# A change to a kernel

A Trainium2 kernel in Tile for eight cores. Each change is traced through the code before it is run; then its result is given, and at the end why.

## The inputs

From the reference program:

~~~python
kernel_name = 'mk_adj_resnorm_d2_adj_r2_90cfc2'
~~~

The reference program's inputs, by name, type and shape, before any split over the cores:

~~~text
x: bfloat16 [4096, 128]
adj: bfloat16 [4096, 4096]
L0_gnn_x2: bfloat16 [4096, 128]
L0_gnn_eps1: bfloat16 [1]
L0_gnn_eps2: bfloat16 [1]
L0_gnn_W1: bfloat16 [3, 128, 128]
L0_gnn_b1: bfloat16 [3, 128]
L0_gnn_W2: bfloat16 [3, 128, 128]
L0_gnn_b2: bfloat16 [3, 128]
L0_gnn_Wm: bfloat16 [128, 256]
L0_gnn_bm: bfloat16 [128]
L1_gnn_gcn_w: bfloat16 [128, 128]
L1_gnn_gcn_b: bfloat16 [128]
L1_gnn_ln_g: bfloat16 [128]
L1_gnn_ln_b: bfloat16 [128]
L1_gnn_w_in: bfloat16 [128, 512]
L1_gnn_conv_w: bfloat16 [256, 4]
L1_gnn_conv_b: bfloat16 [256]
L1_gnn_w_xp: bfloat16 [256, 40]
L1_gnn_w_dt: bfloat16 [8, 256]
L1_gnn_b_dt: bfloat16 [256]
L1_gnn_A_log: bfloat16 [256, 16]
L1_gnn_D_skip: bfloat16 [256]
L1_gnn_w_out: bfloat16 [256, 128]
~~~

## The kernel

This version passes the check below.

~~~python
from contextlib import ExitStack
import concourse.bass as bass
from concourse import mybir
from concourse.masks import make_identity
BF = mybir.dt.bfloat16
F32 = mybir.dt.float32
AF = mybir.ActivationFunctionType
ALU = mybir.AluOpType
GROUP = [list(range(8))]
N = 4096
KB = 32
NS = 2
W = 259
OD, EV = 2, 131
EPS = 1e-5
def input_shard_spec():
    return {}
def kernel(tc, ins, outs):
    nc = tc.nc
    out = outs[0]
    pid_s = nc.sync.partition_id()
    pid_v = nc.vector.partition_id()
    pid_g = nc.gpsimd.partition_id()
    ET = mybir.EngineType
    with (
        tc.tile_pool(name="cst", bufs=1) as cst,
        tc.tile_pool(name="big", bufs=1) as big,
        tc.tile_pool(name="wk", bufs=2) as wk,
        tc.tile_pool(name="ps", bufs=1, space=bass.MemoryType.PSUM) as ps,
        ExitStack() as late,
        tc.manual_schedule(engines={ET.PE, ET.Activation, ET.DVE, ET.Pool, ET.SP}),
    ):
        early = ExitStack()
        st1 = early.enter_context(tc.tile_pool(name="st1", bufs=1))
        ps1 = early.enter_context(tc.tile_pool(name="ps1", bufs=1, space=bass.MemoryType.PSUM))
        def mm(o, l, r, st=True, sp=True):
            nc.tensor.matmul(o, l, r, start=st, stop=sp)
        nc.scalar.preload_act_table_set("natural_log_exp_and_others")
        adj = ins["adj"]
        adj_v = adj[:, :].rearrange("(b p two) k -> b two p k", p=128, two=2)
        adj_n = [st1.tile([128, N], BF, name="adjn", bufs=4) for _ in range(2 * NS)]
        def load_adj(i, pieces):
            w = N // pieces
            for c in range(pieces):
                nc.sync.dma_start(
                    out=adj_n[i][:, c * w:(c + 1) * w],
                    in_=adj_v[bass.ds(pid_s + (i // 2) * 8, 1), i % 2, :, c * w:(c + 1) * w].rearrange("u p k -> (u p) k"),
                )
        xk = st1.tile([128, 16, 2, 128], BF, name="xk")
        x2k = st1.tile([128, 16, 2, 128], BF, name="x2k")
        halo = st1.tile([6, N], BF, name="halo")
        def load_x(t, name):
            v = ins[name][:, :].rearrange("(b p two) f -> p b two f", p=128, two=2)
            for c in range(2):
                nc.sync.dma_start(out=t[:, 8 * c:8 * c + 8], in_=v[:, 8 * c:8 * c + 8])
        load_adj(0, 4)
        load_x(xk, "x")
        load_adj(1, 4)
        load_x(x2k, "L0_gnn_x2")
        load_adj(2, 2)
        load_adj(3, 2)
        wrap = nc.sync.snap((pid_s * 256 + (N - 3)) % N)
        nc.sync.dma_start(out=halo[0:3, :], in_=adj[bass.ds(wrap, 3), :])
        nc.sync.dma_start(out=halo[3:6, :], in_=adj[bass.ds(pid_s * 256 + 2045, 3), :])
        ident = cst.tile([128, 128], BF, name="ident")
        make_identity(nc, ident[:])
        gd = nc.gpsimd.dma_start
        w_nat = cst.tile([128, 8, 128], BF, name="w_nat")
        for t, name in enumerate(("L0_gnn_W1", "L0_gnn_W2")):
            gd(out=w_nat[:, 3 * t:3 * t + 3, :], in_=ins[name][:, :, :].rearrange("l o f -> o l f"))
        gd(out=w_nat[:, 6:8, :], in_=ins["L0_gnn_Wm"][:, :].rearrange("o (t f) -> o t f", t=2))
        bcol_b = cst.tile([128, 9], BF, name="bcol_b")
        for t, name in enumerate(("L0_gnn_eps1", "L0_gnn_eps2")):
            gd(out=bcol_b[:, 6 + t:7 + t], in_=ins[name][:].rearrange("(u o) -> u o", u=1).to_broadcast([128, 1]))
        for t, name in enumerate(("L0_gnn_b1", "L0_gnn_b2")):
            gd(out=bcol_b[:, 3 * t:3 * t + 3], in_=ins[name][:, :].rearrange("l o -> o l"))
        bm_b = cst.tile([128, 128], BF, name="bm_b")
        gd(out=bm_b[:], in_=ins["L0_gnn_bm"][:].rearrange("(u o) -> u o", u=1).to_broadcast([128, 128]))
        gd(out=bcol_b[:, 8:9], in_=ins["L1_gnn_gcn_b"][:].rearrange("(p o) -> p o", o=1))
        OFF_CB, OFF_DT = 0, 256
        brow = cst.tile([128, 512], BF, name="brow")
        nc.vector.memset(brow[:], 0.0)
        w_xp = cst.tile([128, 2, 40], BF, name="w_xp")
        gd(out=w_xp[:], in_=ins["L1_gnn_w_xp"][:, :].rearrange("(a p) k -> p a k", p=128))
        w_in = cst.tile([128, 512], BF, name="w_in")
        gd(out=w_in[:], in_=ins["L1_gnn_w_in"][:, :])
        def late_weights():
            gd(out=cw_b[:], in_=ins["L1_gnn_conv_w"][:, :].rearrange("(a p) k -> p a k", p=128))
            gd(out=w_dt[:], in_=ins["L1_gnn_w_dt"][:, :])
            alog_v = ins["L1_gnn_A_log"][:, :].rearrange("(a c h d) n -> c (d n) a h", a=2, c=8, h=2)
            for a in range(2):
                gd(out=alog_b[:, 2 * a:2 * a + 2], in_=alog_v[bass.ds(pid_g, 1), :, a, :].rearrange("u p h -> (u p) h"))
            for o, name in ((OFF_CB, "L1_gnn_conv_b"), (OFF_DT, "L1_gnn_b_dt")):
                gd(out=brow[0:1, o:o + 256], in_=ins[name][:].rearrange("(u o) -> u o", u=1))
            gd(out=gcn_w[:], in_=ins["L1_gnn_gcn_w"][:, :])
            for t, name in enumerate(("L1_gnn_ln_g", "L1_gnn_ln_b")):
                gd(out=lng_b[:, t:t + 1], in_=ins[name][:].rearrange("(p o) -> p o", o=1))
            gd(out=dsk_b[:], in_=ins["L1_gnn_D_skip"][:].rearrange("(a p) -> p a", p=128))
            gd(out=w_out[:], in_=ins["L1_gnn_w_out"][:, :].rearrange("(a p) o -> p a o", p=128))
        cw_b = cst.tile([128, 2, 4], BF, name="cw_b")
        w_dt = cst.tile([8, 256], BF, name="w_dt")
        alog_b = cst.tile([128, 4], BF, name="alog_b")
        gcn_w = cst.tile([128, 128], BF, name="gcn_w")
        lng_b = cst.tile([128, 2], BF, name="lng_b")
        dsk_b = cst.tile([128, 2], BF, name="dsk_b")
        w_out = cst.tile([128, 2, 128], BF, name="w_out")
        ones = cst.tile([128, 256], BF, name="ones")
        nc.vector.memset(ones[:], 1.0)
        mean_m = cst.tile([128, 128], BF, name="mean_m")
        nc.vector.memset(mean_m[:], 1.0 / 128)
        eighth = cst.tile([128, 128], BF, name="eighth")
        nc.vector.memset(eighth[:], 0.125)
        epsc = cst.tile([128, 1], F32, name="epsc")
        nc.vector.memset(epsc[:], EPS)
        c40 = cst.tile([128, 1], F32, name="c40")
        nc.vector.memset(c40[:], 40.0)
        hmask = cst.tile([128, 8], F32, name="hmask")
        nc.vector.memset(hmask[:], 1.0)
        nc.vector.memset(hmask[:, 0:1], 0.0)
        states = [cst.tile([128, 2 + NS * 1024], BF, name=f"state{q}") for q in range(4)]
        for q in range(4):
            nc.vector.memset(states[q][:, 0:2], 0.0)
        cas = [cst.tile([128, 514], BF, name=f"cas{i}") for i in range(4)]
        for c in cas:
            nc.vector.memset(c[:, 0:1], 0.0)
            nc.vector.memset(c[:, 513:514], 0.0)
        xs_dt = [cst.tile([128, 8, 128], BF, name=f"xsdt{j}") for j in range(NS)]
        for t in xs_dt:
            nc.vector.memset(t[64:128].rearrange("p r m -> p (r m)"), 0.0)
        xs_du = [cst.tile([32, 8, 256], BF, name=f"xsdu{j}") for j in range(NS)]
        bcs = [cst.tile([128, 4, 8, 128], BF, name=f"bcs{j}") for j in range(NS)]
        hm = cst.tile([128, 1], F32, name="hm")
        cen_m = cst.tile([128, 128], BF, name="cen_m")
        w_t = cst.tile([128, 8, 128], BF, name="w_t")
        bcol = cst.tile([128, 9], F32, name="bcol")
        xb = cst.tile([128, NS, 2, 128], BF, name="xb")
        def setup_l0():
            nc.vector.tensor_copy(hm[:], hmask[:, bass.ds(pid_v, 1)])
            nc.vector.tensor_tensor(cen_m[:], ident[:], mean_m[:], ALU.subtract)
            pt = ps.tile([128, 8, 128], BF, name="pt", tag="c", bufs=2)
            for i in range(8):
                nc.tensor.transpose(pt[:, i, :], w_nat[:, i, :], ident[:])
            nc.scalar.copy(w_t[:], pt[:])
        def setup_cols():
            nc.vector.tensor_copy(bcol[:], bcol_b[:])
            nc.vector.tensor_scalar(bcol[:, 6:8], bcol[:, 6:8], 2.0, None, ALU.add)
        def setup_res():
            for j in range(NS):
                nc.vector.tensor_tensor(
                    xb[:, j], xk[:, bass.ds(pid_v + 8 * j, 1)].rearrange("p u two f -> p (u two) f"),
                    bm_b[:].unsqueeze(1).to_broadcast([128, 2, 128]), ALU.add)
        e0 = cst.tile([128, 4, 128], BF, name="e0")
        e1 = cst.tile([128, 4, 128], BF, name="e1")
        es = cst.tile([128, 4, 128], BF, name="es")
        rsel = cst.tile([128, 2, 4, 128], BF, name="rsel")
        a_sc = cst.tile([128, 4], F32, name="a_sc")
        hbias = cst.tile([128, 1], F32, name="hbias")
        lnb_m = cst.tile([128, W], BF, name="lnb_m")
        lng = cst.tile([128, 2], F32, name="lng")
        dsk = cst.tile([128, 2], F32, name="dsk")
        cw = cst.tile([128, 2, 4], F32, name="cw")
        diag = cst.tile([128, 4, 2, 128], BF, name="diag")
        w_k = cst.tile([128, 4, 2, 128], BF, name="w_k")
        xdt_t = cst.tile([8, 2, 128], BF, name="xdt_t")
        w_c = cst.tile([128, 2, 256], BF, name="w_c")
        w_bc = cst.tile([128, 2, 2, 128], BF, name="w_bc")
        def setup_bc():
            for t in range(2):
                for a in range(2):
                    nc.gpsimd.tensor_copy(
                        w_bc[:, a, t, :].rearrange("p (d n) -> p d n", n=16),
                        w_xp[:, a, 8 + 16 * t:24 + 16 * t].unsqueeze(1).to_broadcast([128, 8, 16]),
                    )
        def setup_sel():
            for t, e in ((0, e0), (1, e1)):
                nc.gpsimd.tensor_copy(
                    e[:].rearrange("p (a h) (d n) -> p a (h d) n", a=2, n=16),
                    ident[:, 0:64].rearrange("p (a e c) -> p e a c", a=2, e=2)[:, t].unsqueeze(3).to_broadcast([128, 2, 16, 16]),
                )
            nc.gpsimd.tensor_add(es[:], e0[:], e1[:])
        def setup_diag():
            nc.gpsimd.tensor_copy(cw[:], cw_b[:])
            for k in range(4):
                for a in range(2):
                    nc.gpsimd.tensor_scalar(diag[:, k, a, :], ident[:], cw[:, a, k:k + 1], 0.0, ALU.mult, ALU.add)
        def setup_wk(k):
            pk = ps.tile([128, 2, 128], F32, name="pk", tag="c", bufs=2)
            for a in range(2):
                mm(pk[:, a, :], ones[:, 0:128], diag[:, k, a, :])
            nc.vector.tensor_tensor(w_k[:, k, :, :], pk[:], w_in[:, 0:256].rearrange("p (a c) -> p a c", a=2), ALU.mult)
        def setup_wc1():
            pt = ps.tile([8, 2, 128], BF, name="pt8", tag="c", bufs=2)
            for a in range(2):
                nc.tensor.transpose(pt[:, a, :], w_xp[:, a, 0:8], ident[:])
            nc.vector.tensor_copy(xdt_t[:], pt[:])
        def setup_wc2():
            pk = ps.tile([128, 2, 256], F32, name="pk2", tag="c", bufs=2)
            for a in range(2):
                mm(pk[:, a, :], xdt_t[:, a, :], w_dt[:])
            nc.scalar.copy(w_c[:], pk[:])
        def setup_rsel(t):
            pt = ps.tile([128, 4, 128], BF, name="pt", tag="c", bufs=2)
            for q in range(4):
                nc.tensor.transpose(pt[:, q, :], (e0, e1)[t][:, q, :], ident[:])
            nc.scalar.copy(rsel[:, t, :, :], pt[:])
        def setup_a():
            nc.scalar.activation(a_sc[:], alog_b[:], AF.Exp)
            nc.vector.tensor_scalar(a_sc[:], a_sc[:], -1.0, None, ALU.mult)
            nc.vector.tensor_copy(lng[:], lng_b[:])
            nc.vector.tensor_copy(dsk[:], dsk_b[:])
            nc.vector.tensor_scalar(hbias[:], hm[:], 1e30, -1e30, ALU.mult, ALU.add)
            nc.vector.scalar_tensor_tensor(hbias[:], bcol[:, 8:9], hm[:], hbias[:], ALU.mult, ALU.add)
            nc.vector.tensor_copy(lnb_m[:], lng_b[:, 1:2].to_broadcast([128, W]))
            nc.vector.tensor_scalar(lnb_m[:, 0:OD], lnb_m[:, 0:OD], hm[:], None, ALU.mult)
            nc.vector.tensor_scalar(lnb_m[:, EV - 1:EV], lnb_m[:, EV - 1:EV], hm[:], None, ALU.mult)
        adj_t = big.tile([128, KB, NS * W], BF, name="adj_t")
        x_new = cst.tile([128, NS, 2, 128], BF, name="x_new")
        x_all = big.tile([128, 16, 2, 128], BF, name="x_all")
        g_ps = [ps.tile([128, W], F32, name=f"g{j}", tag=f"g{j}") for j in range(NS)]
        axs = [ps1.tile([128, 2, 128], F32, name="ax", tag="ax", bufs=2) for i in range(4)]
        def layer_norm(srcs, dsts):
            n = len(srcs)
            mv = wk.tile([128, n, 2], F32, name="mv")
            for i, src in enumerate(srcs):
                st = wk.tile([128, 6], F32, name="st")
                nc.vector.bn_stats(st[:], src)
                nc.vector.bn_aggr(mv[:, i, :], st[:])
            yield
            lv = wk.tile([128, n, 1], F32, name="lv")
            nc.scalar.activation(lv[:], mv[:, :, 1:2], AF.Ln, bias=epsc[:])
            nc.scalar.activation(lv[:], lv[:], AF.Exp, scale=-0.5)
            yield
            for i in range(n):
                nc.vector.tensor_scalar(dsts[i], srcs[i], mv[:, i, 0:1], lv[:, i, :], ALU.subtract, ALU.mult)
        def l1_products(i, j, r0=0, r1=8):
            for r in range(r0, r1):
                b, two = (i // 2) * 8 + r, i % 2
                mm(g_ps[j][:], x_all[:, b, two, :], adj_t[:, 2 * b + two, j * W:(j + 1) * W], i == 0 and r == 0, i == 3 and r == 7)
        def tcol(i):
            return (i // 2) * W + (EV, OD)[i % 2]
        def tr(i, b):
            pt = ps.tile([128, 8, 128], BF, name="pt", tag="t", bufs=2)
            for k in range(8):
                kb = b * 8 + k
                src = adj_n[i][:, (kb // 2) * 256:(kb // 2 + 1) * 256].rearrange("p (m two) -> p two m", two=2)[:, kb % 2, :]
                nc.tensor.transpose(pt[:, k, :], src, ident[:])
            dst = adj_t[:, b * 8:(b + 1) * 8, tcol(i):tcol(i) + 128]
            if b % 2:
                nc.scalar.copy(dst, pt[:])
            else:
                nc.vector.tensor_copy(dst, pt[:])
        def prod(i, g):
            t = g // 4
            for kb in range((g % 4) * 8, (g % 4) * 8 + 8):
                mm(axs[i][:, t, :], (xk, x2k)[t][:, kb // 2, kb % 2, :], adj_t[:, kb, tcol(i):tcol(i) + 128], kb == 0, kb == KB - 1)
        def l0_chain(i):
            j, two = i // 2, i % 2
            hs = []
            for t in range(2):
                h = wk.tile([128, 128], BF, name=f"h{t}", bufs=3)
                if t == 0:
                    nc.scalar.mul(h[:], axs[i][:, t, :], bcol[:, 6:7])
                else:
                    nc.vector.tensor_scalar(h[:], axs[i][:, t, :], bcol[:, 7:8], None, ALU.mult)
                hs.append(h)
            yield
            for l in range(3):
                for t in range(2):
                    pl = ps.tile([128, 128], F32, name="pl", tag="c", bufs=2)
                    mm(pl[:], w_t[:, 3 * t + l, :], hs[t][:])
                    h = wk.tile([128, 128], BF, name=f"h{t}", bufs=3)
                    if t == 0:
                        nc.scalar.activation(h[:], pl[:], AF.Relu, bias=bcol[:, 3 * t + l:3 * t + l + 1])
                    else:
                        nc.vector.tensor_scalar(h[:], pl[:], bcol[:, 3 * t + l:3 * t + l + 1], 0.0, ALU.add, ALU.max)
                    hs[t] = h
                yield
            pl = ps.tile([128, 128], F32, name="pl", tag="c", bufs=2)
            mm(pl[:], ident[:], xb[:, j, two, :], True, False)
            for t in range(2):
                mm(pl[:], hs[t][:], w_t[:, 6 + t, :], False, t == 1)
            yield from layer_norm([pl[:]], [x_new[:, j, two, :]])
            dst = x_all[:, j * 8:(j + 1) * 8, two, :]
            with tc.collective(replica_groups=GROUP, shared_outs=[dst], sems=1) as cc:
                (sem,) = cc.sems
                inc = cc.remote_dma_broadcast_einops(dst, x_new[:, j, two, :], remote_sem=sem, repeat="R p f -> S p R f")
                cc.wait_inc(sem, inc, acquire=[dst])
            yield
        def halo_cols():
            pt = ps.tile([128, KB, 6], BF, name="pth", tag="t", bufs=2)
            for kb in range(KB):
                src = halo[:, (kb // 2) * 256:(kb // 2 + 1) * 256].rearrange("p (m two) -> p two m", two=2)[:, kb % 2, :]
                nc.tensor.transpose(pt[:, kb, :], src, ident[0:6, 0:6])
            for j in range(NS):
                nc.vector.tensor_copy(adj_t[:, :, j * W:j * W + 1], pt[:, :, 3 * j:3 * j + 1])
                nc.vector.tensor_copy(adj_t[:, :, j * W + 1:j * W + 2], pt[:, :, 3 * j + 2:3 * j + 3])
                nc.vector.tensor_copy(adj_t[:, :, j * W + EV - 1:j * W + EV], pt[:, :, 3 * j + 1:3 * j + 2])
        late_weights()
        setup_sel()
        setup_bc()
        setup_diag()
        for b in range(4):
            tr(0, b)
        setup_l0()
        for g in range(4):
            prod(0, g)
        tr(1, 0)
        tr(1, 1)
        prod(1, 0)
        tr(1, 2)
        prod(1, 1)
        tr(1, 3)
        prod(1, 2)
        prod(1, 3)
        for g in range(4, 8):
            prod(0, g)
        setup_cols()
        c0, c1, c2, c3 = (l0_chain(i) for i in range(4))
        next(c0)
        for g in range(4):
            prod(1, 4 + g)
            tr(2, g)
            next(c0)
            if g == 1:
                setup_res()
        next(c1)
        prod(2, 0)
        next(c0)
        prod(2, 1)
        tr(3, 0)
        next(c1)
        next(c0)
        prod(2, 2)
        tr(3, 1)
        next(c1)
        prod(2, 3)
        prod(2, 4)
        tr(3, 2)
        next(c1)
        prod(2, 5)
        tr(3, 3)
        next(c1)
        prod(2, 6)
        next(c1)
        prod(2, 7)
        next(c1)
        next(c2)
        halo_cols()
        prod(3, 0)
        prod(3, 1)
        next(c2)
        prod(3, 2)
        next(c2)
        prod(3, 3)
        next(c2)
        prod(3, 4)
        next(c2)
        prod(3, 5)
        next(c2)
        prod(3, 6)
        next(c2)
        prod(3, 7)
        next(c3)
        l1_products(0, 0, 0, 4)
        next(c3)
        l1_products(0, 0, 4, 8)
        next(c3)
        l1_products(0, 1, 0, 4)
        next(c3)
        l1_products(0, 1, 4, 8)
        next(c3)
        l1_products(1, 0, 0, 4)
        next(c3)
        l1_products(1, 0, 4, 8)
        next(c3)
        l1_products(1, 1)
        for k in range(4):
            setup_wk(k)
        setup_wc1()
        setup_a()
        l1_products(2, 0)
        setup_wc2()
        l1_products(3, 0)
        early.close()
        sc = late.enter_context(tc.tile_pool(name="sc", bufs=2, reuse_waits="tile"))
        ps2 = late.enter_context(tc.tile_pool(name="ps2", bufs=1, space=bass.MemoryType.PSUM, reuse_waits="tile"))
        zg = cst.tile([128, NS, 2, 2, 128], BF, name="zg")
        skip = cst.tile([128, NS, 2, 2, 128], BF, name="skip")
        kept = {}
        def own(t):
            return bass.AP(t[:].tensor, t[:, OD:OD + 1].offset, [t[:].ap[0], [EV - OD, 2], [1, 128]])
        def chain(j):
            def pst(shape, name, tag=None):
                return ps.tile(shape, F32, name=name, tag=tag or ("c", "t")[j], bufs=1 if tag else 2)
            gt = wk.tile([128, W], BF, name="gt")
            nc.scalar.copy(gt[:], g_ps[j][:])
            yield
            ph = pst([128, W], "ph")
            mm(ph[:], gcn_w[:], gt[:])
            hr = wk.tile([128, W], BF, name="hr")
            if j == 0:
                for c0, c1 in ((0, OD), (EV - 1, EV)):
                    nc.vector.tensor_scalar(hr[:, c0:c1], ph[:, c0:c1], hbias[:], 0.0, ALU.add, ALU.max)
                nc.scalar.activation(own(hr), own(ph), AF.Relu, bias=bcol[:, 8:9])
            else:
                nc.scalar.activation(hr[:], ph[:], AF.Relu, bias=bcol[:, 8:9])
            yield
            pc = pst([128, W], "pc")
            mm(pc[:], cen_m[:], hr[:])
            sq = wk.tile([128, W], BF, name="sq")
            nc.scalar.activation(sq[:], pc[:], AF.Square)
            yield
            pv = pst([128, W], "pv")
            mm(pv[:], mean_m[:], sq[:])
            rs = wk.tile([128, W], F32, name="rsw")
            nc.scalar.activation(rs[:], pv[:], AF.Ln, bias=epsc[:])
            nc.scalar.activation(rs[:], rs[:], AF.Exp, scale=-0.5)
            yield
            hn = wk.tile([128, W], BF, name="hn")
            nc.vector.tensor_tensor(hn[:], pc[:], rs[:], ALU.mult)
            h = wk.tile([128, W], BF, name="hln")
            if j == 0:
                nc.vector.scalar_tensor_tensor(h[:], hn[:], lng[:, 0:1], lnb_m[:], ALU.mult, ALU.add)
            else:
                nc.vector.tensor_scalar(h[:], hn[:], lng[:, 0:1], lng[:, 1:2], ALU.mult, ALU.add)
            yield
            taps = ((OD - 2, EV - 1, OD - 1, EV), (EV - 1, OD - 1, EV, OD))
            ev = wk.tile([128, 2, 256], F32, name="ev")
            u = wk.tile([128, 2, 2, 128], BF, name="u")
            uf = u[:].rearrange("p a e m -> p a (e m)")
            pxs = []
            for a in range(2):
                px = pst([128, 2, 128], "px")
                pxf = px[:].rearrange("p e m -> p (e m)")
                mm(pxf, brow[:, OFF_CB + a * 128:OFF_CB + (a + 1) * 128], ones[:, 0:256], True, False)
                for e in range(2):
                    for k in range(4):
                        mm(px[:, e, :], w_k[:, k, a, :], h[:, taps[e][k]:taps[e][k] + 128], False, e == 1 and k == 3)
                nc.vector.tensor_scalar(ev[:, a, :], pxf, -40.0, None, ALU.max)
                pxs.append(pxf)
            yield
            for a in range(2):
                nc.scalar.activation(ev[:, a, :], ev[:, a, :], AF.Exp, scale=-1.0)
            for a in range(2):
                nc.scalar.activation(ev[:, a, :], ev[:, a, :], AF.Ln, bias=1.0)
            for a in range(2):
                nc.scalar.activation(ev[:, a, :], ev[:, a, :], AF.Exp, scale=-1.0)
                nc.vector.tensor_tensor(uf[:, a, :], pxs[a], ev[:, a, :], ALU.mult)
            yield
            pd = pst([128, 2, 256], "pd")
            pbc = pst([128, 2, 256], "pbc")
            for o in range(2):
                mm(pd[:, o, :], brow[:, OFF_DT + o * 128:OFF_DT + (o + 1) * 128], ones[:, 0:256], True, False)
                for a in range(2):
                    mm(pd[:, o, :], w_c[:, a, o * 128:(o + 1) * 128], uf[:, a, :], False, a == 1)
            for t in range(2):
                for a in range(2):
                    mm(pbc[:, t, :], w_bc[:, a, t, :], uf[:, a, :], a == 0, a == 1)
            bcb = wk.tile([128, 4, 128], BF, name="bcb")
            nc.vector.tensor_copy(bcb[:], pbc[:].rearrange("p t (e m) -> p (t e) m", e=2))
            yield
            av = wk.tile([128, 2, 256], F32, name="av")
            nc.scalar.activation(av[:], pd[:], AF.Abs)
            nc.scalar.activation(av[:], av[:], AF.Exp, scale=-1.0)
            nc.scalar.activation(av[:], av[:], AF.Ln, bias=1.0)
            sdt = wk.tile([128, 2, 2, 128], BF, name="sdt")
            nc.vector.scalar_tensor_tensor(sdt[:].rearrange("p a e m -> p a (e m)"), pd[:], 0.0, av[:], ALU.max, ALU.add)
            sdu = wk.tile([128, 2, 2, 128], BF, name="sdu")
            nc.vector.tensor_tensor(sdu[:], sdt[:], u[:], ALU.mult)
            kept[j] = (h, u, bcb, sdu, sdt)
            yield
        def exchange(j):
            h, u, bcb, sdu, sdt = kept[j]
            dt_d, du_d, bc_d = xs_dt[j][0:64, :, :], xs_du[j][:], bcs[j][:]
            with tc.collective(replica_groups=GROUP, shared_outs=[dt_d, du_d, bc_d], sems=3) as cc:
                s0, s1, s2 = cc.sems
                inc_b = cc.remote_dma_broadcast_einops(bc_d, bcb[:], remote_sem=s2, repeat="R p g m -> S p g R m")
                inc_t = cc.remote_dma_broadcast_einops(
                    dt_d, sdt[:].rearrange("p a e m -> p (a e) m"), remote_sem=s0,
                    rearrange="R (S c) g m -> S (g c) R m", sizes=dict(S=8))
                inc_u = cc.remote_dma_broadcast_einops(
                    du_d, sdu[:].rearrange("p a e m -> p a (e m)"), remote_sem=s1,
                    rearrange="R (S c) a f -> S (a c) R f", sizes=dict(S=8))
                cc.wait_inc(s0, inc_t, acquire=[dt_d])
                cc.wait_inc(s1, inc_u, acquire=[du_d])
                cc.wait_inc(s2, inc_b, acquire=[bc_d])
        skz = cst.tile([128, NS, 2, 2, 128], BF, name="skz")
        def gate(j):
            h, u, bcb, sdu, sdt = kept[j]
            pz = ps.tile([128, 2, 2, 128], F32, name="pz", tag="c", bufs=2)
            for a in range(2):
                for e in range(2):
                    mm(pz[:, a, e, :], w_in[:, 256 + a * 128:384 + a * 128], h[:, (EV, OD)[e]:(EV, OD)[e] + 128])
            pzf = pz[:].rearrange("p a e m -> p a (e m)")
            ez = wk.tile([128, 2, 256], F32, name="ez")
            nc.scalar.activation(ez[:], pzf, AF.Relu, bias=c40[:])
            nc.scalar.activation(ez[:], ez[:], AF.Exp, scale=-1.0, bias=c40[:])
            yield
            nc.scalar.activation(ez[:], ez[:], AF.Ln, bias=1.0)
            nc.scalar.activation(ez[:], ez[:], AF.Exp, scale=-1.0)
            yield
            nc.vector.tensor_tensor(zg[:, j].rearrange("p a e m -> p a (e m)"), pzf, ez[:], ALU.mult)
            pr = wk.tile([128, 128], BF, name="pr")
            nc.gpsimd.tensor_tensor(pr[:], bcb[:, 0, :], bcb[:, 2, :], ALU.mult)
            for a in range(2):
                nc.scalar.mul(skip[:, j, a], u[:, a], dsk[:, a:a + 1])
            yield
            pcb = ps.tile([128, 128], F32, name="pcb", tag="c", bufs=2)
            mm(pcb[:], eighth[:], pr[:])
            yield
            tcb = wk.tile([128, 2, 128], BF, name="tcb")
            nc.vector.tensor_tensor(tcb[:], sdu[:, :, 0, :], pcb[:].unsqueeze(1).to_broadcast([128, 2, 128]), ALU.mult)
            yield
            nc.gpsimd.tensor_tensor(skip[:, j, :, 0, :], skip[:, j, :, 0, :], tcb[:], ALU.add)
            yield
            nc.vector.tensor_tensor(skz[:, j], skip[:, j], zg[:, j], ALU.mult)
            yield
        steps = [(j, hf, q) for j in range(NS) for hf in range(2) for q in range(4)]
        NST = len(steps)
        live = {}
        def s_dma(s):
            j, hf, q = steps[s]
            r0 = 4 * hf
            ur = sc.tile([128, 4, 2, 128], BF, name="ur", bufs=4)
            nc.sync.dma_start(
                out=ur[:].rearrange("p r e m -> p (r e m)"),
                in_=xs_du[j][8 * q:8 * q + 8, r0:r0 + 4, :].rearrange("p r f -> p (r f)").unsqueeze(1).to_broadcast([8, 16, 1024]))
            live[s] = dict(ur=ur)
        def s_exp(s):
            j, hf, q = steps[s]
            d = live[s]
            xf = xs_dt[j][:, 4 * hf:4 * hf + 4, :].rearrange("p r m -> p (r m)")
            pa = ps2.tile([128, 2, 512], F32, name="pa")
            mm(pa[:, 0, :], e0[:, q, :], xf)
            mm(pa[:, 1, :], e1[:, q, :], xf)
            psm = ps.tile([128, 512], F32, name="psm", tag="g0")
            mm(psm[:], es[:, q, :], xf)
            d["a01"] = sc.tile([128, 2, 512], BF, name="a01", bufs=3)
            nc.scalar.activation(d["a01"][:], pa[:], AF.Exp, scale=a_sc[:, q:q + 1])
            d["ap"] = sc.tile([128, 512], F32, name="ap", bufs=3)
            nc.scalar.activation(d["ap"][:], psm[:], AF.Exp, scale=a_sc[:, q:q + 1])
        def s_bb(s):
            j, hf, q = steps[s]
            d = live[s]
            d["bb"] = sc.tile([128, 2, 512], BF, name="bb", bufs=3)
            nc.vector.tensor_tensor(
                d["bb"][:].rearrange("p e (r m) -> p e r m", r=4), d["ur"][:].rearrange("p r e m -> p e r m"),
                bcs[j][:, 0:2, 4 * hf:4 * hf + 4, :], ALU.mult)
        def s_pool(s):
            j, hf, q = steps[s]
            d = live[s]
            d["w"] = sc.tile([128, 512], BF, name="w", bufs=3)
            (nc.vector if s == 0 else nc.gpsimd).tensor_tensor(d["w"][:], d["bb"][:, 0, :], d["a01"][:, 1, :], ALU.mult)
            nc.gpsimd.tensor_tensor(
                cas[q][:, 1:513], bcs[j][:, 2, 4 * hf:4 * hf + 4, :].rearrange("p r m -> p (r m)"), d["a01"][:, 0, :], ALU.mult)
        def s_beta(s):
            d = live[s]
            d["pb"] = ps.tile([128, 512], F32, name="pb", tag="t", bufs=2)
            mm(d["pb"][:], ident[:], d["bb"][:, 1, :], True, False)
            mm(d["pb"][:], ident[:], d["w"][:], False, True)
        def s_scan(s):
            j, hf, q = steps[s]
            d = live[s]
            st = states[q]
            o = (2 * j + hf) * 512
            init = 0.0 if o == 0 else st[:, o + 1:o + 2]
            nc.vector.tensor_tensor_scan(st[:, o + 2:o + 514], d["ap"][:], d["pb"][:], init, ALU.mult, ALU.add)
        def s_y(s):
            j, hf, q = steps[s]
            d = live[s]
            st = states[q]
            o = (2 * j + hf) * 512
            d["y1"] = sc.tile([128, 512], BF, name="y1")
            c1 = bcs[j][:, 3, 4 * hf:4 * hf + 4, :].rearrange("p r m -> p (r m)")
            nc.vector.tensor_tensor(d["y1"][:], c1, st[:, o + 2:o + 514], ALU.mult)
            d["y0"] = sc.tile([128, 514], BF, name="y0")
            nc.vector.tensor_tensor(d["y0"][:], cas[q][:], st[:, o:o + 514], ALU.mult)
        ys = {}
        def s_out(s):
            j, hf, q = steps[s]
            d = live.pop(s)
            if q == 0:
                live["yp"] = ps.tile([128, 512], F32, name="yp", tag="g1")
            yp = live["yp"]
            mm(yp[:], rsel[:, 1, q, :], d["y1"][:], q == 0, False)
            mm(yp[:], rsel[:, 0, q, :], d["y0"][:, 1:513], False, q == 3)
            if q == 3:
                if hf == 0:
                    ys[j] = sc.tile([64, 8, 128], BF, name="ys")
                nc.scalar.copy(ys[j][:, 4 * hf:4 * hf + 4, :].rearrange("p r m -> p (r m)"), yp[0:64, :])
        def finish(j):
            yr = sc.tile([128, 4, 128], BF, name="yr")
            with tc.collective(replica_groups=GROUP, shared_outs=[yr[:]], sems=1) as cc:
                (sem,) = cc.sems
                inc = cc.remote_dma_broadcast_einops(
                    yr[:], ys[j][:], remote_sem=sem, rearrange="R (g c) S m -> S (R c) g m", sizes=dict(g=4))
                cc.wait_inc(sem, inc, acquire=[yr[:]])
            yield
            yield
            po = [ps.tile([128, 128], F32, name=f"po{e}", tag="c", bufs=2) for e in range(2)]
            for e in range(2):
                mm(po[e][:], ident[:], x_new[:, j, e, :], True, False)
                for a in range(2):
                    mm(po[e][:], skz[:, j, a, e, :], w_out[:, a, :], False, False)
            yg = sc.tile([128, 2, 2, 128], BF, name="yg")
            nc.vector.tensor_tensor(yg[:], yr[:].rearrange("p (a e) m -> p a e m", e=2), zg[:, j], ALU.mult)
            for e in range(2):
                for a in range(2):
                    mm(po[e][:], yg[:, a, e, :], w_out[:, a, :], False, a == 1)
            yield
            fo = sc.tile([128, 2, 128], BF, name="fo")
            yield from layer_norm([po[e][:] for e in range(2)], [fo[:, e, :] for e in range(2)])
            yield
            fa = sc.tile([128, 8, 256], BF, name="fa")
            with tc.collective(replica_groups=GROUP, shared_outs=[fa[:]], sems=1) as cc:
                (sem,) = cc.sems
                inc = cc.remote_dma_broadcast_einops(fa[:], fo[:].rearrange("p e f -> p (e f)"), remote_sem=sem, repeat="R p f -> S p R f")
                cc.wait_inc(sem, inc, acquire=[fa[:]])
            nc.scalar.dma_start(
                out=out[j * 2048:(j + 1) * 2048, :].rearrange("(r p two) f -> p r (two f)", p=128, two=2), in_=fa[:])
            yield
        c0, c1 = chain(0), chain(1)
        junk = ps2.tile([128, 2, 512], F32, name="junk", tag="pa")
        def warm(n=1):
            for _ in range(n):
                mm(junk[:, 0, :], ident[:], adj_t[:, 0, 0:512])
        next(c0)
        l1_products(2, 1)
        next(c0)
        l1_products(3, 1)
        next(c0)
        next(c1)
        setup_rsel(0)
        next(c0)
        next(c1)
        setup_rsel(1)
        warm()
        next(c1)
        next(c0)
        next(c1)
        warm(2)
        for _ in range(3):
            next(c0)
            warm(2)
            next(c1)
            warm(2)
        next(c0)
        warm(4)
        exchange(0)
        next(c1)
        warm(4)
        def bg_gen():
            yield from gate(0)
            yield from gate(1)
        bg = bg_gen()
        fin = iter(())
        s_dma(0)
        s_dma(1)
        s_dma(2)
        s_exp(0)
        for _ in c1:
            pass
        exchange(1)
        s_bb(0)
        s_pool(0)
        s_exp(1)
        s_bb(1)
        s_beta(0)
        for s in range(NST):
            if s + 3 < NST:
                s_dma(s + 3)
            if s + 2 < NST:
                s_exp(s + 2)
            s_scan(s)
            if s + 2 < NST:
                s_bb(s + 2)
            s_y(s)
            if s + 1 < NST:
                s_pool(s + 1)
                s_beta(s + 1)
            s_out(s)
            if s > 0:
                next(bg, None)
                next(bg, None)
            if s >= 8:
                next(fin, None)
            if s == 7:
                for _ in bg:
                    pass
                fin = finish(0)
        for _ in fin:
            pass
        for _ in finish(1):
            pass
~~~

## The check

Each version is built for the chip and then run in the instruction-level simulator with its race detector on. The run must end, and the outputs must be finite and agree with the reference within bounds. A version can fail by a data race, a semaphore race, a deadlock, NaN or inf, wrong values, a read of memory that it has not written, or a refusal by the build. The simulator fills memory that was never written with NaN and refuses most reads of bytes that still belong to an earlier tile. Tile gives a tile its slot at its first write; tiles of one tag take their slots in the order in which the code first writes them, while other ready work may be reordered; a deadlock over slots is found when the kernel is built. The race detector takes semaphore waits and drains, with what follows from them, as order. Queue order serves between TensorE's matmuls and transposes, except in the row-tile case below; on another engine it does not order a compute instruction's write after an earlier compute instruction's read, whatever the distance. It also counts as data races, when nothing orders them, two engines on one PSUM bank and 32-partition quadrant, reads included; two matmuls from different row tiles of one tiling mode into one bank and quadrant; and two Pool instructions in which different Q7 cores both read or both write the same 16 partitions, the cores being counted from each operand's start partition. A wait on an engine's compute instruction covers its earlier compute instructions. Most reads of SBUF or PSUM bytes last written under another tensor's name are refused, padding included.

## Change 1, to the kernel above

~~~diff
--- before.py
+++ after.py
@@ -154,7 +154,8 @@
         es = cst.tile([128, 4, 128], BF, name="es")
         rsel = cst.tile([128, 2, 4, 128], BF, name="rsel")
         a_sc = cst.tile([128, 4], F32, name="a_sc")
-        hbias = cst.tile([128, 1], F32, name="hbias")
+        mrow = cst.tile([128, W], BF, name="mrow")
+        nc.vector.memset(mrow[:], 0.0)
         lnb_m = cst.tile([128, W], BF, name="lnb_m")
         lng = cst.tile([128, 2], F32, name="lng")
         dsk = cst.tile([128, 2], F32, name="dsk")
@@ -199,7 +200,7 @@
                 mm(pk[:, a, :], xdt_t[:, a, :], w_dt[:])
             nc.scalar.copy(w_c[:], pk[:])
         def setup_rsel(t):
-            pt = ps.tile([128, 4, 128], BF, name="pt", tag="c", bufs=2)
+            pt = ps.tile([128, 4, 128], BF, name="pt", tag="g0")
             for q in range(4):
                 nc.tensor.transpose(pt[:, q, :], (e0, e1)[t][:, q, :], ident[:])
             nc.scalar.copy(rsel[:, t, :, :], pt[:])
@@ -208,8 +209,8 @@
             nc.vector.tensor_scalar(a_sc[:], a_sc[:], -1.0, None, ALU.mult)
             nc.vector.tensor_copy(lng[:], lng_b[:])
             nc.vector.tensor_copy(dsk[:], dsk_b[:])
-            nc.vector.tensor_scalar(hbias[:], hm[:], 1e30, -1e30, ALU.mult, ALU.add)
-            nc.vector.scalar_tensor_tensor(hbias[:], bcol[:, 8:9], hm[:], hbias[:], ALU.mult, ALU.add)
+            for c0, c1 in ((0, OD), (EV - 1, EV)):
+                nc.vector.tensor_scalar(mrow[0:1, c0:c1], hm[0:1, :].to_broadcast([1, c1 - c0]), 1e30, -1e30, ALU.mult, ALU.add)
             nc.vector.tensor_copy(lnb_m[:], lng_b[:, 1:2].to_broadcast([128, W]))
             nc.vector.tensor_scalar(lnb_m[:, 0:OD], lnb_m[:, 0:OD], hm[:], None, ALU.mult)
             nc.vector.tensor_scalar(lnb_m[:, EV - 1:EV], lnb_m[:, EV - 1:EV], hm[:], None, ALU.mult)
@@ -387,8 +388,6 @@
         zg = cst.tile([128, NS, 2, 2, 128], BF, name="zg")
         skip = cst.tile([128, NS, 2, 2, 128], BF, name="skip")
         kept = {}
-        def own(t):
-            return bass.AP(t[:].tensor, t[:, OD:OD + 1].offset, [t[:].ap[0], [EV - OD, 2], [1, 128]])
         def chain(j):
             def pst(shape, name, tag=None):
                 return ps.tile(shape, F32, name=name, tag=tag or ("c", "t")[j], bufs=1 if tag else 2)
@@ -396,14 +395,11 @@
             nc.scalar.copy(gt[:], g_ps[j][:])
             yield
             ph = pst([128, W], "ph")
-            mm(ph[:], gcn_w[:], gt[:])
+            if j == 0:
+                mm(ph[:], ones[:, 0:128], mrow[:], True, False)
+            mm(ph[:], gcn_w[:], gt[:], j == 1, True)
             hr = wk.tile([128, W], BF, name="hr")
-            if j == 0:
-                for c0, c1 in ((0, OD), (EV - 1, EV)):
-                    nc.vector.tensor_scalar(hr[:, c0:c1], ph[:, c0:c1], hbias[:], 0.0, ALU.add, ALU.max)
-                nc.scalar.activation(own(hr), own(ph), AF.Relu, bias=bcol[:, 8:9])
-            else:
-                nc.scalar.activation(hr[:], ph[:], AF.Relu, bias=bcol[:, 8:9])
+            nc.scalar.activation(hr[:], ph[:], AF.Relu, bias=bcol[:, 8:9])
             yield
             pc = pst([128, W], "pc")
             mm(pc[:], cen_m[:], hr[:])
@@ -471,19 +467,22 @@
             yield
         def exchange(j):
             h, u, bcb, sdu, sdt = kept[j]
-            dt_d, du_d, bc_d = xs_dt[j][0:64, :, :], xs_du[j][:], bcs[j][:]
-            with tc.collective(replica_groups=GROUP, shared_outs=[dt_d, du_d, bc_d], sems=3) as cc:
-                s0, s1, s2 = cc.sems
-                inc_b = cc.remote_dma_broadcast_einops(bc_d, bcb[:], remote_sem=s2, repeat="R p g m -> S p g R m")
+            dt_d, du_d = xs_dt[j][0:64, :, :], xs_du[j][:]
+            b_d, c_d = bcs[j][:, 0:2], bcs[j][:, 2:4]
+            with tc.collective(replica_groups=GROUP, shared_outs=[dt_d, du_d, b_d, c_d], sems=4) as cc:
+                s0, s1, s2, s3 = cc.sems
+                inc_b = cc.remote_dma_broadcast_einops(b_d, bcb[:, 0:2, :], remote_sem=s2, repeat="R p g m -> S p g R m")
                 inc_t = cc.remote_dma_broadcast_einops(
                     dt_d, sdt[:].rearrange("p a e m -> p (a e) m"), remote_sem=s0,
                     rearrange="R (S c) g m -> S (g c) R m", sizes=dict(S=8))
                 inc_u = cc.remote_dma_broadcast_einops(
                     du_d, sdu[:].rearrange("p a e m -> p a (e m)"), remote_sem=s1,
                     rearrange="R (S c) a f -> S (a c) R f", sizes=dict(S=8))
+                inc_c = cc.remote_dma_broadcast_einops(c_d, bcb[:, 2:4, :], remote_sem=s3, repeat="R p g m -> S p g R m")
                 cc.wait_inc(s0, inc_t, acquire=[dt_d])
                 cc.wait_inc(s1, inc_u, acquire=[du_d])
-                cc.wait_inc(s2, inc_b, acquire=[bc_d])
+                cc.wait_inc(s2, inc_b, acquire=[b_d])
+                cc.wait_inc(s3, inc_c, acquire=[c_d])
         skz = cst.tile([128, NS, 2, 2, 128], BF, name="skz")
         def gate(j):
             h, u, bcb, sdu, sdt = kept[j]
@@ -597,19 +596,28 @@
                 cc.wait_inc(sem, inc, acquire=[yr[:]])
             yield
             yield
-            po = [ps.tile([128, 128], F32, name=f"po{e}", tag="c", bufs=2) for e in range(2)]
-            for e in range(2):
-                mm(po[e][:], ident[:], x_new[:, j, e, :], True, False)
+            def early_part(o, e):
+                mm(o, ident[:], x_new[:, j, e, :], True, False)
                 for a in range(2):
-                    mm(po[e][:], skz[:, j, a, e, :], w_out[:, a, :], False, False)
+                    mm(o, skz[:, j, a, e, :], w_out[:, a, :], False, False)
+            if j == 0:
+                pt = ps.tile([128, 2, 128], F32, name="po", tag="c", bufs=2)
+                po = [pt[:, e, :] for e in range(2)]
+            else:
+                po = [ps.tile([128, 128], F32, name=f"po{e}", tag="c", bufs=2)[:] for e in range(2)]
+                for e in range(2):
+                    early_part(po[e], e)
             yg = sc.tile([128, 2, 2, 128], BF, name="yg")
             nc.vector.tensor_tensor(yg[:], yr[:].rearrange("p (a e) m -> p a e m", e=2), zg[:, j], ALU.mult)
+            yield
             for e in range(2):
+                if j == 0:
+                    early_part(po[e], e)
                 for a in range(2):
-                    mm(po[e][:], yg[:, a, e, :], w_out[:, a, :], False, a == 1)
+                    mm(po[e], yg[:, a, e, :], w_out[:, a, :], False, a == 1)
             yield
             fo = sc.tile([128, 2, 128], BF, name="fo")
-            yield from layer_norm([po[e][:] for e in range(2)], [fo[:, e, :] for e in range(2)])
+            yield from layer_norm(po, [fo[:, e, :] for e in range(2)])
             yield
             fa = sc.tile([128, 8, 256], BF, name="fa")
             with tc.collective(replica_groups=GROUP, shared_outs=[fa[:]], sems=1) as cc:
@@ -621,9 +629,10 @@
             yield
         c0, c1 = chain(0), chain(1)
         junk = ps2.tile([128, 2, 512], F32, name="junk", tag="pa")
+        junks = [junk[:, 0, :]]
         def warm(n=1):
             for _ in range(n):
-                mm(junk[:, 0, :], ident[:], adj_t[:, 0, 0:512])
+                mm(junks[-1], ident[:], adj_t[:, 0, 0:512])
         next(c0)
         l1_products(2, 1)
         next(c0)
@@ -654,18 +663,19 @@
             yield from gate(1)
         bg = bg_gen()
         fin = iter(())
+        junks.append(ps.tile([128, 512], F32, name="junk2", tag="g1")[:])
         s_dma(0)
         s_dma(1)
         s_dma(2)
         s_exp(0)
-        for _ in c1:
-            pass
-        exchange(1)
+        warm(2)
+        s_exp(1)
+        warm(6)
         s_bb(0)
         s_pool(0)
-        s_exp(1)
         s_bb(1)
         s_beta(0)
+        warm(4)
         for s in range(NST):
             if s + 3 < NST:
                 s_dma(s + 3)
@@ -679,15 +689,17 @@
                 s_pool(s + 1)
                 s_beta(s + 1)
             s_out(s)
-            if s > 0:
-                next(bg, None)
-                next(bg, None)
+            if s == 0:
+                for _ in c1:
+                    pass
+                exchange(1)
+            next(bg, None)
             if s >= 8:
                 next(fin, None)
             if s == 7:
-                for _ in bg:
-                    pass
                 fin = finish(0)
+        for _ in bg:
+            pass
         for _ in fin:
             pass
         for _ in finish(1):
~~~

### Trace

1. The hunks, in diff order.
 - `hbias` (4 B) goes; `mrow` [128, 259] BF (518 B) comes, zeroed on DVE.
 - `setup_rsel` takes its PSUM tile from tag `g0` instead of `c`.
 - `setup_a` writes columns 0, 1 and 130 of partition 0 of `mrow`.
 - `chain(0)` adds the mask by a matmul; `own` and the split Relu go.
 - `exchange` sends the B and C halves of `bcb` apart, with four semaphores.
 - `finish(0)` puts both `po` halves in one bank; a yield is added.
 - `warm` targets `junks[-1]`, later `junk2` in tag `g1`.
 - `s_exp(1)` moves up; the last part of `c1` and `exchange(1)` move behind `s_out(0)`; `bg` advances once a trip.

2. Space in SBUF at the fullest point, padded to 32 B per partition. `cst` is 80,320 B (the states 16,512, `cas` 4,224, `bcs` 16,384, `xs_du` 8,192, `mrow` 544 and the rest). `wk` is 31,296 B, `big` 33,152 + 8,192 = 41,344 B, `st1` 32,768 + 3 × 8,192 = 57,344 B. The sum is 210,304 B. The Trainium skill gives about 208 KiB usable, so about 2,500 B remain. The change added 544 − 32 = 512 B. `sc` is unchanged and smaller than the `st1` region it follows.

3. PSUM banks: `c` 2, `t` 2, `g0` 1, `g1` 1, and `ax` 2 or later `pa` 2, which makes 8. No tag is added. The new `g0` and `g1` tiles are 1 KiB and 2 KiB, within one bank each.

4. The mask. `hm` is 0 on core 0 and 1 elsewhere. `tensor_scalar(..., 1e30, -1e30, ALU.mult, ALU.add)` gives −1e30 on core 0 and exactly 0 elsewhere. Only row 0 of `mrow` is nonzero, so `ones.T @ mrow` gives −1e30 once on every output row in those three columns and 0 in the other 256. For j = 0 the flags are start, then `j == 1` = False with stop, so the second matmul adds. Relu then gives 0 on core 0's halo, as `hbias` did, and −1e30 is finite in bf16 and fp32. The memset precedes the partial write, and `hm` comes from `setup_l0`, long before `setup_a`. The operands are SBUF bf16 with K = 128, M = 128, N = 259: legal for TensorE.

5. Is `g0` free for `setup_rsel(0)`? `g_ps[0]` finishes with `l1_products(3, 0)` and is read by `nc.scalar.copy(gt[:], g_ps[j][:])` in the first `next(c0)`. `setup_rsel(0)` is written after the third. The second `pt` waits for the first's copy, and `psm` of `s_exp(0)` comes after both. There is no reader of an old `g0` tile behind a new one.

6. `junk2` in `g1`: `g_ps[1]` ends with `l1_products(3, 1)` and is read in c1's first step, before the append. The warm calls 2 + 6 + 4 are its only accesses, and `yp` is first written in `s_out(0)` afterwards. `junk` keeps `pa` only until the `warm(4)` before the append, so `s_exp(0)` gets `pa`. All `junk2` writers are full-array TensorE matmuls, ordered by queue.

7. Tag `t` is the tight one. The calls give c1 eight steps before `s_exp(0)`. Its `pd` is therefore live, unread until step 9, while `pbc` was read by the `bcb` copy. `s_beta(0)` now needs a `t` bank before `pd` is read. Would a rotation over two slots make `pb(0)` wait for `pd`? That would be a cycle: `sdt`, which reads `pd`, is behind `s_scan(0)` on DVE, and the scan needs `pb(0)`.

8. The passing code decides this. There, in tag `c`, `pc` of chain 0 is written in step 3 and read by `hn` in step 5. Between them come `setup_rsel(0)`'s `pt` and then `pv`. Under rotation `pv` would need `pc`'s slot, although `hn` needs `pv`; that version would not build. Slots thus come from whatever is free. Here `pb(0)` takes `pbc`'s bank, `s_scan(0)` reads it, and `pb(1)` in trip 0 takes the same bank again. Then c1's step 9 reads `pd` and frees the other one. Trip 1 onward has both.

9. Queues around the move. DVE: bb(0), w(0), bb(1), scan(0), bb(2), y(0), then `sdt` and `sdu`. ACT: exp(0), exp(1), exp(2), then `av`. PE: the s_exp(0) and s_exp(1) matmuls, beta(0), exp(2), beta(1), out(0). Nothing up to `s_out(0)` reads a result of c1's step 9. `s_exp(1)` waits for exp(0)'s reads of `pa` and `psm`, and both are earlier on ACT. `a01` and `ap` have three buffers for steps 0 to 2.

10. `exchange(1)` fills `xs_du[1]`, `xs_dt[1]` and `bcs[1]`. First readers: `s_dma(8)` in trip 5, `s_exp(8)` and `s_bb(8)` in trip 6. `exchange(1)` is in trip 0 on every core, so its waits stand before those reads.

11. The split transfer. Destination `bcs[j][:, 0:2]` with source `bcb[:, 0:2, :]`, and 2:4 likewise, keep g equal at 2 under the same pattern. Rows 0, 1 feed `s_bb`; 2 and 3 feed `s_pool` and `s_y`. Each half has its own semaphore (`s2`, `s3`) and its own `acquire`, so no wait can be met by the other half. The collective's internals are not printed.

12. `bg`: each gate has seven yields. Gate 0 takes trips 0 to 6, gate 1 trips 7 to 13. `kept[1]` is set in trip 0. `skz[0]` is written in trip 6. `finish(0)` starts in trip 8, allocates in trip 10 and multiplies in trip 11, so `skz[0]` and `zg[0]` exist. `skz[1]` exists after trip 13, before `finish(1)`.

13. Tag `c` in the tail: gate 1's `pz` is live in trips 7 to 9, `pcb` in 10 and 11. `po` is first written in trip 11 and read to trip 14. At most two are live. `finish(1)` takes two tiles after `fin` is drained.

14. Two groups share `po`'s bank. Does e = 1's start spoil e = 0? The Trainium skill says that a first matmul clears the bank's bits, not its data, and harms only a group still open. The loop runs the three early and two late matmuls of e = 0 to `a == 1` before e = 1 starts. The partial sum is complete by then, and `layer_norm(po, ...)` reads after both.

15. Weighing: the riskiest access is `pb(0)` beside a live `pd`, closed by `pbc`'s earlier copy into `bcb` and by free-slot allocation. Next is the shared `po` bank, closed by the per-e loop. No fault was found on the printed lines; what remains is unseen collective limits and the narrow SBUF margin. The forecast is a pass.

Verdict before the run: it passes the check (chance of passing: 86 in 100).

### Result

The version passed the check.

## Why change 1 passed

A near version deadlocked:

~~~text
concourse.bass_interp.DeadlockException: Deadlock detected!
Tile pa_1221 (needed by I-1222, InstMatmult from kernel.py::37) is waiting for a slot of tag 'pa' (without tag= or offset=, a tile's tag is its name) of pool 'ps2' (bufs=1); all of that tag's slots are held by junk_1014.
Tile ur_1342 (needed by I-1343, InstDMACopy from kernel.py::524) is waiting for a slot of tag 'ur' (without tag= or offset=, a tile's tag is its name) of pool 'sc' (bufs=4); all of that tag's slots are held by ur_1217, ur_1219, ur_1261, ur_1314.
If the tiles on a line above must be live at the same time, raise bufs= for their tag or give some of them another tag.
[cut]
~~~

From that version to this one:

~~~diff
--- before.py
+++ after.py
@@ -630,7 +630,8 @@
         c0, c1 = chain(0), chain(1)
         junk = ps2.tile([128, 2, 512], F32, name="junk", tag="pa")
+        junks = [junk[:, 0, :]]
         def warm(n=1):
             for _ in range(n):
-                mm(junk[:, 0, :], ident[:], adj_t[:, 0, 0:512])
+                mm(junks[-1], ident[:], adj_t[:, 0, 0:512])
         next(c0)
         l1_products(2, 1)
@@ -663,4 +664,5 @@
         bg = bg_gen()
         fin = iter(())
+        junks.append(ps.tile([128, 512], F32, name="junk2", tag="g1")[:])
         s_dma(0)
         s_dma(1)
~~~

The near version broke at the PSUM tag `pa`, which has one slot. A slot returns only after the tile's last access. In the near version `warm` always wrote `junk[:, 0, :]`, and `warm(2)`, `warm(6)` and `warm(4)` are written after `s_exp(0)`. So `junk` was still to be written when `s_exp(0)` needed its own `pa` tile. TensorE, under `manual_schedule`, could not reach those later writes past the stalled matmul. The message names this: `pa_1221`, needed by an InstMatmult, waits while the slot is held by `junk_1014`.

The `ur` line is likely a consequence: `s_pool(0)` puts `w` on DVE and reads `a01` from the stalled step, so `s_bb(1)` behind it cannot free its `ur`.

Here `junks.append(...)` sends the later warm calls to `junk2` in tag `g1`, and `mm(junks[-1], ...)` picks it up. `junk` ends with the `warm(4)` before the append. `g1` is free then: `g_ps[1]` was copied to `gt` in c1's first step, and `yp` is first written in `s_out(0)`, after the last warm call. In the kernel before the change, no warm call followed `s_exp(0)`. The deciding rule follows from the code and the message.

On a chip. No chip run of this version is shown, and a pass in the simulator leaves that open.

The trace in hindsight. The forecast was right. Step 6 decided it: `junk` keeps `pa` only until the `warm(4)` before the append, and `junk2` lies between the `gt` copy and `yp` in `g1`. Step 15 ranked `pb(0)` beside a live `pd` as riskiest, while the near version broke at `pa`. The counts recompute: 210,304 B of SBUF, eight PSUM banks, eight steps of c1 before `s_exp(0)`, seven yields per gate. The pass settles for build and simulator the doubts about space, the tag `t` slots and the shared `po` bank. Step 8 inferred free-slot allocation from the older kernel. Step 11 noted that the collective's internals are not printed.

To carry over. When filler matmuls are added after a point where another tile of a one-slot tag is first written, check that the filler's target has its last access before that write, or lies in a tag free over that span.
